# A change to a kernel

A Trainium2 kernel in raw Bass. Each change is traced through the code before it is run; then its result is given, and at the end why.

## The inputs

From the reference program:

~~~python
kernel_name = 'mk_sandwich_d1_jaxref_r4_190b6e'
_drawn_inputs = setup_inputs
def setup_inputs(seed: int=0):
    np.random.seed(seed)
    _w = jnp.asarray
    def _L0_attn_setup():
        import jax, jax.numpy as jnp
        import numpy as np
        H = 16
        def rotate_half(x):
            x1 = x[..., ::2]
            x2 = x[..., 1::2]
            return jnp.concatenate((-x2, x1), axis=-1)
        def rope_cache(n, hd):
            freqs = 10000.0 ** (-jnp.arange(0, hd, 2, dtype=jnp.float32) / hd)
            angles = jnp.arange(n, dtype=jnp.float32)[:, None] * freqs
            sin = jnp.sin(angles)
            cos = jnp.cos(angles)
            sin = jnp.stack([sin, sin], axis=-1).reshape(n, hd)
            cos = jnp.stack([cos, cos], axis=-1).reshape(n, hd)
            return (sin, cos)
        key = jax.random.key(seed)
        k1, k2, k3 = jax.random.split(key, 3)
        dim, inner = (256, 256)
        x = jax.random.normal(k1, (2, 512, dim), dtype=jnp.float32)
        w_qkv = jax.random.normal(k2, (dim, 3 * inner), dtype=jnp.float32) * dim ** (-0.5)
        w_out = jax.random.normal(k3, (inner, dim), dtype=jnp.float32) * inner ** (-0.5)
        b_out = jnp.zeros((dim,), dtype=jnp.float32)
        return {'x': x, 'w_qkv': w_qkv, 'w_out': w_out, 'b_out': b_out}
    _L0_attn_in = _L0_attn_setup()
    def _L0_ffn_setup():
        import jax, jax.numpy as jnp
        import numpy as np
        TOP_K = 2
        key = jax.random.key(seed)
        ks = jax.random.split(key, 7)
        B, L, D, H, E, S = (2, 512, 256, 128, 16, 512)
        s = lambda fan_in: (1.0 / np.sqrt(fan_in)).astype(np.float32)
        return {'x': jax.random.normal(ks[0], (B, L, D), jnp.float32), 'gate_w': jax.random.normal(ks[1], (E, D), jnp.float32) * s(D), 'w1': jax.random.normal(ks[2], (E, H, D), jnp.float32) * s(D), 'w2': jax.random.normal(ks[3], (E, D, H), jnp.float32) * s(H), 'sfc1': jax.random.normal(ks[4], (S, D), jnp.float32) * s(D), 'sfc2': jax.random.normal(ks[5], (S, D), jnp.float32) * s(D), 'sfc3': jax.random.normal(ks[6], (D, S), jnp.float32) * s(S)}
    _L0_ffn_in = _L0_ffn_setup()
    _d = {'L0_attn_x': _L0_attn_in['x'], 'L0_attn_w_qkv': _L0_attn_in['w_qkv'], 'L0_attn_w_out': _L0_attn_in['w_out'], 'L0_attn_b_out': _L0_attn_in['b_out'], 'L0_ffn_gate_w': _L0_ffn_in['gate_w'], 'L0_ffn_w1': _L0_ffn_in['w1'], 'L0_ffn_w2': _L0_ffn_in['w2'], 'L0_ffn_sfc1': _L0_ffn_in['sfc1'], 'L0_ffn_sfc2': _L0_ffn_in['sfc2'], 'L0_ffn_sfc3': _L0_ffn_in['sfc3']}
    _x0 = _d['L0_attn_x']
    _d['L0_attn_x'] = jax.random.normal(jax.random.fold_in(jax.random.key(seed), 1), (8, 512, 256), dtype=_x0.dtype)
    del _x0
    return _d
def setup_inputs(seed=0):
    import zlib
    import numpy as np
    out = dict(_drawn_inputs(seed))
    spreads = {'L0_attn_b_out': (0.0, 0.1)}
    factors = {}
    for name, (base, spread) in spreads.items():
        noise = np.random.default_rng([zlib.crc32(name.encode()), seed]).standard_normal(out[name].shape)
        drawn = base * np.exp(spread * noise) if base else spread * noise
        out[name] = jnp.asarray(drawn.astype(out[name].dtype))
    for name, factor in factors.items():
        out[name] = (out[name] * factor).astype(out[name].dtype)
    return out
~~~

## The kernel

This version passes the check below. Parts that the changes do not touch are left out, as marked.

~~~python
import math
import concourse.bass as bass
from concourse import mybir
from contextlib import ExitStack
B, N, D, H, HD = 8, 512, 256, 16, 16
P = 128
QT = N // P
DC = D // P
GH = 4
ROW = D + 2
PADS = 2 * B * N
NT = B * QT
E, HID = 16, 128
S = 512
SC = S // P
# ... lines 16 to 22 left out
CHUNKS = ALL // N + 2
NG = H // GH
NGT = B * NG
# ... lines 26 to 33 left out
def attention(nc, ctx, x_in, w_qkv, cos_in, sin_in, ident_in, turns, rows_in, split, later_weights, X, O_rows, ident, pad,
              banks, held_parts, qk, v_first, halves, norm_parts, ahead):
    def sb(name, shape, dt=F32):
        return ctx.enter_context(nc.sbuf_tensor(name, shape, dt))
    def sem(name):
        return ctx.enter_context(nc.semaphore(name))
    w_hi, w_lo, xt_hi, xt_lo = held_parts
    stats, meanvar, vareps, rstd = norm_parts
    cos = sb("cos", [P, QT, HD])
    sin = sb("sin", [P, QT, HD])
# ... lines 44 to 46 left out
    one_rows, zero_rows = chunk[0][0:HD, :], chunk_hi[0][0:HD, :].bitcast(F32)
    O = O_rows[:, :, 0:D]
    qk_raw = [sb(f"qk_raw{i}", [P, 2 * D]) for i in range(2)]
    scratch = sb("scratch", [P, QT * D])
    xn = scratch[:, :].rearrange("p (t d) -> p t d", d=D)
    rope_a, rope_b = scratch[:, 0:2 * D], scratch[:, 2 * D:4 * D]
    v_aug = [v_first, sb("v_aug1", [P, QT, H, 2 * HD])]
    turned_hi = [sb(f"turned_hi{k}", [P, N], F32R) for k in "qk"]
    turned_lo = [sb(f"turned_lo{k}", [P, N], F32R) for k in "qk"]
    q_st = [sb(f"q_st{i}", [P, 4, N], F32R) for i in range(3)]
    k_st = [sb(f"k_st{i}", [P, 4, N], F32R) for i in range(3)]
    probs_all = sb("probs", [P, 4, 2, N])
    probs = [[probs_all[:, 2 * k + p, :, :] for p in range(2)] for k in range(2)]
    w_raw = probs_all[:, 0:2, :, :].rearrange("p a b n -> p (a b n)")[:, 0:DC * 3 * D].rearrange("p (c n) -> p c n", c=DC)
    turned = turns[0:4 * N, :].rearrange("(j k c p a) d -> j k c p (a d)", j=2, k=2, c=2, a=2)
# ... lines 62 to 65 left out
    turned_av, o_blocks = sb("turned_av", [P, N]), sb("o_blocks", [P, N // 32, 32])
    rden = sb("rden", [P, N // 32])
    score, ring, av, misc = banks[0], banks[1:3], banks[3], banks[4]
    DOUBLE = NGT * 8 - 14
# ... lines 70 to 77 stand in the diff
        sem(x) for x in "var_done rstd_done xn_done xt_ps xth_done xtl_done".split())
    qk_ps, qk_out, v_ps, v_done, rope_part, rope_part_v, rope_sum, qk_done = (
        sem(x) for x in "qk_ps qk_out v_ps v_done rope_part rope_part_v rope_sum qk_done".split())
    turn_ps, high_done, low_done, nat_ps, max_done, nm_hi, nm_done = (
        sem(x) for x in "turn_ps high_done low_done nat_ps max_done nm_hi nm_done".split())
    mt_ps, mt_done, sc_ps, exp_done, av_ps, av_read, rden_done, on_done, o_done = (
        sem(x) for x in "mt_ps mt_done sc_ps exp_done av_ps av_read rden_done on_done o_done".split())
    chunk_high, chunk_low = (sem(x) for x in "chunk_high chunk_low".split())
    chunk_in, chunk_out = ([sem(f"{x}{i}") for i in range(2)] for x in ("chunk_in", "chunk_out"))
    stored, placed = ([sem(f"{x}{k}") for k in "qk"] for x in ("stored", "placed"))
    max_placed = [sem(f"max_placed{i}") for i in range(2)]
    x_v = x_in.rearrange("b (t p) d -> p (b t) d", p=P)
# ... lines 90 to 93 left out
    ROUNDS = [(G, r) for G in range(-5, NGT) for r in range(8)]
    TAIL = [(NGT, r) for r in range(4)]
    def natural_at(G, r):
        n = G * 8 + r + LEAD
        return (n // 8, n // 4 % 2, n % 4) if 0 <= n < NGT * 8 else None
    def av_at(G, r):
        if r % 2:
# ... lines 101 to 130 stand in the diff
            cols = slice(8 * half, 8 * half + 8)
            engine.tensor_tensor(heads(b)[:, :, cols], src[:, :, 1 - half::2],
                                 sin[:, t, cols].unsqueeze(1).broadcast_to([P, 2 * H, 8]), ALU.mult).then_inc(done, 1)
    def wait_placed(engine, J, kind):
        engine.wait_ge(placed[kind], 16 * 6 * (J + 1))
    def operands(G, p):
        return (st[G // 2 % 3][:, G % 2 * 2 + p, :] for st in (q_st, k_st))
# ... lines 138 to 143 stand in the diff
        sp.dma_start(ident[:, :], ident_in).then_inc(tables, 16)
        sp.dma_start(cos[:, :, :], cos_in.rearrange("(t p) d -> p t d", p=P)).then_inc(tables, 16)
        sp.dma_start(sin[:, :, :], sin_in.rearrange("(t p) d -> p t d", p=P)).then_inc(tables, 16)
        sp.dma_start(X[:, QT:2 * QT, :], x_v[:, QT:2 * QT, :]).then_inc(x_second, 16)
        experts_t, w_out, gate_t, b_out = later_weights
        split_v = split.rearrange("c p a k r -> c k p a r")
        def load_chunk(c):
# ... lines 151 to 154 left out
            elif c == CHUNKS - 2:
                heads = w_out.rearrange("(a g d) f -> g a d f", a=2, d=HD)
                for g in range(GH):
                    sp.dma_start(chunk[c % 2][32 * g:32 * g + 32, :], heads[g]).then_inc(chunk_in[c % 2], 16)
# ... lines 159 to 161 left out
        def store_chunk(c):
            sp.wait_ge(chunk_low, c + 1)
            for k, src in enumerate((chunk_hi[c % 2].bitcast(F32), chunk[c % 2])):
                sp.dma_start(split_v[c, k], src.rearrange("p (a r) -> p a r", r=P)).then_inc(chunk_out[c % 2], 16)
        def store(J, kind):
# ... lines 167 to 181 stand in the diff
                for a in range(2):
                    i = 2 * p + a
                    sp.dma_start(q_st[G // 2 % 3][64 * a + 48:64 * a + 50, G % 2 * 2 + p, :].bitcast(F32),
                                 max_rows[2 * QT * i:2 * QT * (i + 1), :].bitcast(F32)).then_inc(max_placed[G % 2], 16)
        sp.wait_ge(consts, 1)
        for i in range(3):
            for st, rows in ((q_st, zero_rows), (k_st, one_rows)):
                for a in range(2):
# ... lines 190 to 222 stand in the diff
                for i in range(2):
                    sp.wait_ge(chunk_out[i], 32 * (CHUNKS // 2))
                sp.wait_ge(v_ps, 2 * B)
                sp.wait_ge(turn_ps, 4 * B)
                sp.wait_ge(av_ps, (B - 1) * NG * QT)
                ahead["sync"](sp)
            if G == 0:
                sp.dma_start(rows_in[E * REGION:, :].rearrange("(s p) d -> p s d", p=P), pad[:, :].unsqueeze(1).broadcast_to([P, E, ROW])).then_inc(filled, 16)
        sp.wait_ge(filled, 16)
    def gpsimd_engine(pool):
# ... lines 233 to 241 left out
        def row_scale(b):
            pool.wait_ge(var_done, b + 1)
            if b > 0:
                pool.wait_ge(xn_done, b * QT)
# ... lines 246 to 260 stand in the diff
        def max_split(Gn):
            maxima = negmax[Gn % 2][:, :, :]
            part = lambda c: parts[:, :, c, :].rearrange("p i t -> p t i")
            pool.wait_ge(max_done, Gn * 8 + 8)
            if Gn > 0:
                pool.wait_ge(mt_ps, Gn)
            nc.gpsimd.tensor_copy(part_r[:, :, :], maxima).then_inc(nm_hi, 1)
            pool.wait_ge(nm_hi, Gn + 1)
            nc.gpsimd.tensor_copy(part(0), part_r[:, :, :].bitcast(F32)).then_inc(nm_done, 1)
            nc.gpsimd.tensor_tensor(part(1), maxima, part_r[:, :, :].bitcast(F32), ALU.subtract).then_inc(nm_done, 1)
        def chunk_rest(c):
            pool.wait_ge(chunk_high, c + 1)
# ... lines 273 to 291 stand in the diff
            if G % NG == 3 and b < B:
                rope_add(b, 0)
            if chunk_at(G - 1) is not None:
                chunk_rest(chunk_at(G - 1))
            if G % NG == 3 and b < B:
                for t in (1, 2):
                    rotated(b, t)
                    rope_add(b, t)
            ahead["gpsimd"](pool, G)
    def scalar_engine(act):
        def a_job(b, what, n, bank=misc):
            if what == "xt":
                act.wait_ge(xt_ps, b * DC + n + 1)
                if b > 0 and n == 0:
                    act.wait_ge(v_ps, b * 2)
                nc.scalar.copy(xt_hi[:, n, :], bank[:, :]).then_inc(xth_done, 1)
            if what == "qk":
                act.wait_ge(qk_ps, b * QT + n + 1)
                if b * QT + n > 1:
                    act.wait_ge(qk_done, b * QT + n - 1)
                nc.scalar.copy(qk_raw[n % 2][:, :], bank[:, :]).then_inc(qk_out, 1)
            if what == "v":
                act.wait_ge(v_ps, b * 2 + n + 1)
                if b > 1 and n == 0:
                    act.wait_ge(av_ps, (b - 1) * NG * QT)
                nc.scalar.copy(v_aug[b % 2][:, 2 * n:2 * n + 2, :, 0:HD].rearrange("p t h d -> p (t h) d"),
                               bank[:, :].rearrange("p (h d) -> p h d", d=HD)).then_inc(v_done, 1)
        def turned_high(J, kind, bank=misc):
            act.wait_ge(turn_ps, J * 2 + kind + 1)
            if J > 0:
                act.wait_ge(stored[kind], 32 * J)
            nc.scalar.copy(turned_hi[kind][:, :], bank[:, :]).then_inc(high_done, 1)
        def misc_job(what, Gm, p):
            if what == "turn":
                turned_high(Gm, p)
            elif what == "m":
                act.wait_ge(mt_ps, Gm + 1)
                if Gm > 0:
                    act.wait_ge(max_placed[(Gm - 1) % 2], 64 * ((Gm - 1) // 2 + 1))
                nc.scalar.copy(max_rows[:, :], misc[0:GH * 2 * QT, 0:P]).then_inc(mt_done, 1)
            else:
                a_job(Gm, what, p)
        def operand_done():
            act.wait_ge(v_ps, 2 * B)
            act.wait_ge(o_done, 2 * DC)
# ... lines 337 to 347 stand in the diff
                before = G * QT + r // 2 - 1
                if before > 0:
                    act.wait_ge(av_ps, before)
                for a in range(2):
                    act.wait_ge(sc_ps, R * 2 + a + 1)
                    nc.scalar.activation(probs[r // 2 % 2][r % 2][:, a, :], score_of(R)[:, a, :], ACT.Exp,
# ... lines 354 to 359 stand in the diff
                nc.scalar.copy(chunk_hi[c % 2], chunk[c % 2]).then_inc(chunk_high, 1)
            ahead["scalar"](act, G, r, operand_done)
    def vector_engine(dve):
        def norm_stats(b, t):
            dve.sem_inc(held, 1)
            nc.vector.bn_stats(stats[:, t, :], X[:, b * QT + t, :]).then_inc(stats_done, 1)
        def norm_aggregate(b):
            dve.wait_ge(stats_done, b * QT + QT)
            dve.sem_inc(held, 1)
# ... lines 369 to 372 left out
        def norm_apply(b, t):
            if t == 0:
                dve.wait_ge(rstd_done, b + 1)
                if b > 0:
                    dve.wait_ge(qk_done, b * QT)
                if b > 0:
                    dve.wait_ge(xt_ps, b * DC)
            nc.vector.tensor_scalar(xn[:, t, :], X[:, b * QT + t, :], meanvar[:, t, 0:1], rstd[:, t:t + 1],
                                    ALU.subtract, ALU.mult).then_inc(xn_done, 1)
        def xt_low(b, c, bank=misc):
            dve.wait_ge(xth_done, b * DC + c + 1)
            nc.vector.tensor_tensor(xt_lo[:, c, :], bank[:, :], xt_hi[:, c, :].bitcast(F32),
                                    ALU.subtract).then_inc(xtl_done, 1)
        def turned_low(J, kind, bank=misc):
            dve.wait_ge(high_done, J * 2 + kind + 1)
            nc.vector.tensor_tensor(turned_lo[kind][:, :], bank[:, :], turned_hi[kind][:, :].bitcast(F32),
                                    ALU.subtract).then_inc(low_done, 1)
        def row_max(Gn, p, t):
            dve.wait_ge(nat_ps, number(Gn, p, t) + 1)
            if t == 0 and p == 0 and Gn > 1:
                dve.wait_ge(nm_done, (Gn - 1) * 2)
            nc.vector.tensor_reduce(negmax[Gn % 2][:, t, 2 * p:2 * p + 2], ring[t % 2][:, :, :], AX.X, ALU.max,
                                    negate=True).then_inc(max_done, 1)
        def turn_values(Gn):
            dve.wait_ge(av_ps, Gn * QT + QT)
            if Gn > 0:
                dve.wait_ge(on_done, Gn)
            nc.vector.transpose(turned_av[:, :], av[:, :]).then_inc(av_read, 1)
            dve.wait_ge(av_read, Gn + 1)
            nc.vector.reciprocal(rden[:, :], turned_av[:, HD::2 * HD]).then_inc(rden_done, 1)
        def normalise(Gn):
            half = Gn % 2
            dve.wait_ge(rden_done, Gn + 1)
            if Gn > 1 and half == 0:
                dve.wait_ge(o_done, Gn // 2)
            nc.vector.tensor_tensor(
                o_blocks[:, :, half * HD:(half + 1) * HD],
                turned_av[:, :].rearrange("p (q j) -> p q j", j=2 * HD)[:, :, 0:HD],
                rden[:, :].unsqueeze(2).broadcast_to([P, N // 32, HD]), ALU.mult).then_inc(on_done, 1)
        def turn_back(Gn):
            b, c = Gn // NG, Gn % NG // 2
            dve.wait_ge(on_done, Gn + 1)
            if Gn == NGT - NG + 1:
                dve.wait_ge(chunk_out[1], 32 * (CHUNKS // 2))
            nc.vector.transpose(turned_rows(O, b, c), o_blocks[:, :, :].rearrange("p (a q) j -> p a (q j)", a=2)).then_inc(o_done, 1)
        dve.wait_ge(x_first, 16)
        for t in range(QT):
            norm_stats(0, t)
        norm_aggregate(0)
        dve.wait_ge(w_hi_done, 1)
        nc.vector.tensor_tensor(w_lo[:, :, :], w_raw[:, :, :], w_hi[:, :, :].bitcast(F32),
                                ALU.subtract).then_inc(w_split, 1)
# ... lines 425 to 449 stand in the diff
                xt_low(*before[1:])
            if before and before[0] == "turn":
                turned_low(*before[1:])
            if r == 1 and G > 0:
                turn_values(G - 1)
            if r == 2 and G > 0:
                normalise(G - 1)
            if r == 3 and G > 0 and G % 2 == 0:
                turn_back(G - 1)
# ... lines 459 to 465 stand in the diff
                norm_aggregate(norm_at(G))
            if norm_at(G) is not None and r == 7:
                for t in range(QT):
                    norm_apply(norm_at(G), t)
            ahead["vector"](dve, G, r)
    def tensor_engine(pe):
        def a_job(b, what, n, bank=misc):
            if what == "xt":
                if n == 0:
                    pe.wait_ge(xn_done, b * QT + QT)
                for t in range(QT):
                    last = nc.tensor.transpose(bank[:, t * P:(t + 1) * P], xn[:, t, n * P:(n + 1) * P], ident[:, :])
                last.then_inc(xt_ps, 1)
                return
            if what == "qk":
                if n == 0:
                    pe.wait_ge(xtl_done, b * DC + DC)
                tiles, cols, width = [n], slice(0, 2 * D), 2 * D
            else:
                tiles, cols, width = [2 * n, 2 * n + 1], slice(2 * D, 3 * D), D
            terms = [(k, t, c, x, w) for k, t in enumerate(tiles) for c in range(DC)
                     for x, w in ((xt_lo, w_hi), (xt_hi, w_lo), (xt_hi, w_hi))]
            for j, (k, t, c, x, w) in enumerate(terms):
                last = nc.tensor.matmul(bank[:, k * width:(k + 1) * width], x[:, c, t * P:(t + 1) * P], w[:, c, cols],
                                        start=j == 0, stop=j == len(terms) - 1, skip_group_check=True)
# ... lines 491 to 497 stand in the diff
                pe.wait_ge(low_done, Gm * 2 + n + 1)
            elif what == "m":
                pe.wait_ge(mt_done, Gm + 1)
# ... lines 501 to 507 stand in the diff
            b, half = J // 2, J % 2
            pe.wait_ge(qk_done, b * QT + QT)
            for t in range(QT):
                last = nc.tensor.transpose(bank[:, t * P:(t + 1) * P], qk[b % 2][:, t, (2 * kind + half) * P:(2 * kind + half + 1) * P],
                                           ident[:, :])
            last.then_inc(turn_ps, 1)
        def misc_job(job):
            what, Gm, p = job
            misc_free(job)
            if what == "turn":
                turn_job(Gm, p)
            elif what == "m":
                pe.wait_ge(nm_done, Gm * 2 + 2)
                nc.tensor.transpose(misc[0:GH * 2 * QT, 0:P], parts[:, :, :, :].rearrange("p i c t -> p (i c t)"),
                                    ident[:, :]).then_inc(mt_ps, 1)
            else:
                a_job(Gm, what, p)
        def natural_scores(Gn, p, t):
            if t == 0:
                for kind in range(2):
# ... lines 528 to 533 stand in the diff
                rows = slice(64 * a, 64 * a + 48)
                last = nc.tensor.matmul(half[:, a, :], q[rows, t * P:(t + 1) * P], k[rows, :],
                                        start=True, stop=True)
            last.then_inc(nat_ps, 1)
        def scores(G, p, kt, a):
            R = G * 8 + kt * 2 + p
            if kt == 0 and a == 0:
                pe.wait_ge(max_placed[G % 2], 64 * (G // 2 + 1))
            if R == DOUBLE + 1:
                pe.wait_ge(max_done, NGT * 8 - 1)
            elif R > DOUBLE:
# ... lines 545 to 550 stand in the diff
        def attend(G, kt):
            b, g = G // NG, G % NG
            pe.wait_ge(exp_done, G * 16 + kt * 4 + 4)
# ... lines 554 to 560 stand in the diff
                pe.wait_ge(v_done, b * 2 + 2)
            for i in range(GH):
                last = nc.tensor.matmul(av[32 * i:32 * i + 32, :], v_aug[b % 2][:, kt, g * GH + i, :],
                                        probs[kt % 2][i // 2][:, i % 2, :], start=kt == 0, stop=kt == QT - 1)
            last.then_inc(av_ps, 1)
# ... lines 566 to 584 stand in the diff
            if natural_at(G, r):
                natural_scores(*natural_at(G, r))
            if 0 <= G < NGT:
                scores(G, r % 2, r // 2, 1)
            if av_at(G, r):
# ... lines 590 to 595 stand in the diff
def run_block(nc, sync=None, gpsimd=None, scalar=None, vector=None, tensor=None):
    with nc.Block() as block:
        if sync:
            block.sync(sync)
# ... lines 600 to 607 left out
def products(nc, out_ap, pieces, first=True, last=True):
    n = 3 * len(pieces)
    terms = [pair for st, mv in pieces for pair in ((st[1], mv[0]), (st[0], mv[1]), (st[0], mv[0]))]
    for k, (a, b) in enumerate(terms):
# ... lines 612 to 617 left out
def feed_forward(nc, ctx, iota_in, upper_in, split, rows_in, rows_out, out, X, O_rows, ident, pad, before):
    def sb(name, shape, dt=F32):
        return ctx.enter_context(nc.sbuf_tensor(name, shape, dt))
    def sem(name):
        return ctx.enter_context(nc.semaphore(name))
# ... lines 623 to 633 left out
    with ExitStack() as for_attention:
        qk = [for_attention.enter_context(nc.sbuf_tensor(f"qk{i}", [P, QT, 2 * D], F32)) for i in range(2)]
        v_first = for_attention.enter_context(nc.sbuf_tensor("v_aug0", [P, QT, H, 2 * HD], F32))
# ... lines 637 to 639 left out
    banks += [ctx.enter_context(nc.psum_tensor(x, [P, N], F32)) for x in ("av", "misc")]
# ... lines 641 to 643 left out
    ring, bank_y = ([banks[i][:, h, :] for h in range(2)] for i in (1, 2))
    bank_a, bank_g = (banks[0][:, h, :] for h in range(2))
    bank_s = [banks[3][:, :], banks[4][:, :]]
    split_v = split.rearrange("c p a k r -> p c a k r")
    def part(T, c0, n):
        return [T[:, c0 // P:(c0 + n) // P, k, :].rearrange("p a r -> p (a r)") if n == P else
                T[:, c0 // P:(c0 + n) // P, k, :] for k in range(2)]
    weight = lambda c0, n: part(shared, c0 - S1, n)
    whole_of = lambda T: T[:, :, :, :].rearrange("p (c a) k r -> p c a k r", a=SC).bitcast(F32)
    asem = lambda name: sem("a_" + name)
    tr_s, hi_s, lo_s, a_s, g_s, silu_s, h_s, hh_s, hl_s, y_s, kept_s = (
        sem("shared_" + x) for x in "tr hi lo a g silu h hh hl y kept".split())
    sums_s, ag_s, var_s, pow_s, nmr_s, z_s, held = (sem("norm_" + x) for x in "sums ag var pow nmr z held".split())
    ROWS = [0, 2, 4, 6, 7, 1, 3, 5]
    EARLY = 5
    small_in, shared_in, consts_in, consts, masks, set_s = (asem(x) for x in "small_in shared_in consts_in consts masks set".split())
    oh_s, ol_s, proj_s, z1_s, x2_s, xt_s, xh_s, xl_s = (
        asem(x) for x in "oh ol proj z1 x2 xt xh xl".split())
    gate_s, lt_s, lg_s, gap_s, ratio_s, taken_s, route_s, both_s, wts_s, rank_s, slot_s = (
        asem(x) for x in "gate lt lg gap ratio taken route both wts rank slot".split())
    first_rows, copied, scattered = ([asem(f"{x}{i}") for i in range(2)] for x in ("first_rows", "copied", "scattered"))
    total_s, summed_s, table_s, end_s, inverse_s, counts_s, turned_s, zeroed, weights_in = (
        asem(x) for x in "total summed table end inverse counts turned zeroed weights_in".split())
    WO, GW, BIAS = 0, DC * D, DC * D + DC * P
    LAST = B + 1
    def ring_jobs():
        order = []
        for s in range(LAST + 1):
            order += [("rank", s - 2, 0), *[("xt", s - 1, c) for c in range(DC)], ("gate", s - 1, 0), ("l", s - 1, 0)]
        return [job for job in order if live(job[1])] + [("total", 0, 0), ("turn", 0, 0)]
    RING = {job: n for n, job in enumerate(ring_jobs())}
    RING_AT = ring_jobs()
# ... lines 676 to 683 left out
    def operand_free(engine, b):
        if b == B - 1:
            engine.wait_ge(proj_s, 2 * B)
        else:
            if b > 1:
                engine.wait_ge(gate_s, b - 1)
            if b % 2 == 0 and b > 0:
                engine.wait_ge(g_s, b // 2 * SC)
    def ring_free(pe, job):
# ... lines 693 to 695 left out
        kind, b, c = RING_AT[n - 2]
# ... lines 697 to 704 left out
    def turn(pe, b):
# ... lines 706 to 711 left out
                last = nc.tensor.transpose(ring_of(("xt", b, c))[:, t * P:(t + 1) * P], O[:, b * QT + t, c * P:(c + 1) * P], ident[:, :])
# ... lines 713 to 761 left out
    def high(act, b):
        for c in range(DC):
# ... lines 764 to 766 left out
            nc.scalar.copy(operand(b)[0][:, c, :], ring_of(("xt", b, c))[:, :]).then_inc(xh_s, 1)
# ... lines 768 to 772 left out
    def low(dve, b):
        hi, lo = operand(b)
        for c in range(DC):
            dve.wait_ge(xh_s, b * DC + c + 1)
            nc.vector.tensor_tensor(lo[:, c, :], ring_of(("xt", b, c))[:, :], hi[:, c, :].bitcast(F32), ALU.subtract).then_inc(xl_s, 1)
    def statistics(dve, s, i, source, to):
        n = 2 * s + i
        dve.sem_inc(held, 1)
# ... lines 781 to 785 left out
        dve.sem_inc(held, 1)
# ... lines 787 to 793 left out
    def residual_rows(dve, s):
        dve.wait_ge(pow_s, s + 1)
        for t in range(QT):
            nc.vector.scalar_tensor_tensor(X[:, s * QT + t, :], bank_y[t // 2][:, t % 2 * D:(t % 2 + 1) * D], rstd[:, t:t + 1],
                                           X[:, s * QT + t, :], ALU.mult, ALU.add).then_inc(z1_s, 1)
# ... lines 799 to 853 left out
    with ExitStack() as sub:
        sbt = lambda name, shape, dt=F32: sub.enter_context(nc.sbuf_tensor("a_" + name, shape, dt))
        upper = sbt("upper", [P, P])[:, :]
        iota = sbt("iota", [P, E])
        places = sbt("places", [P, NT + 1])
# ... lines 859 to 877 left out
        def sync(sp):
# ... lines 879 to 881 left out
            for b in range(B):
# ... lines 883 to 889 left out
                for i in range(2):
# ... lines 891 to 893 left out
                    sp.dma_start(second_rows[i][:, :, 0:D], O[:, t:t + 2, :]).then_inc(copied[i], 16)
                    sp.dma_start(second_rows[i][:, :, D:ROW], extra[:, t:t + 2, :]).then_inc(copied[i], 16)
# ... lines 896 to 903 left out
        def gpsimd(pool):
# ... lines 905 to 909 left out
            def scatter(b, i, k):
# ... lines 911 to 918 left out
                if k == 1:
                    pool.wait_ge(copied[i], 32 * (b + 1))
# ... lines 921 to 937 left out
        def scalar(act):
# ... lines 939 to 948 left out
            def keep(i):
                b = ROWS[i]
                act.wait_ge(y_s, i * SC + SC)
                for h in range(2):
                    act.wait_ge(first_rows[h], 32 * (b + 1))
                    act.wait_ge(copied[h], 32 * (b + 1))
# ... lines 955 to 988 left out
        def vector(dve):
# ... lines 990 to 996 left out
            def best_two(b):
                bank_l = ring_of(("l", b, 0))
                dve.wait_ge(lg_s, b + 1)
                dve.sem_inc(held, 1)
# ... lines 1001 to 1020 left out
            def count(b):
# ... lines 1022 to 1025 left out
                nc.vector.tensor_reduce(counted[:, :], window[b % 2][:, :, :].bitcast(F32).rearrange("p w e -> p e w"),
                                        AX.X, ALU.add).then_inc(summed_s, 1)
# ... lines 1028 to 1037 left out
            def slot_rows(b):
# ... lines 1039 to 1046 left out
                nc.vector.tensor_reduce(slots[:, :], chosen[:, :, :], AX.X, ALU.add).then_inc(table_s, 1)
# ... lines 1048 to 1059 left out
            def ends():
# ... lines 1061 to 1064 left out
                for i, shift in enumerate((1, 2, 4, 8)):
                    src, to = end[i % 2], end[1 - i % 2]
# ... lines 1067 to 1076 left out
            def tables():
                dve.wait_ge(turned_s, 1)
                nc.vector.tensor_copy(tables_i[:, :], ring_of(("turn", 0, 0))[0:2, 0:TILES]).then_inc(counts_s, 1)
            nc.vector.memset(window[0][:, 0, :].bitcast(F32), 0.0).then_inc(summed_s, 1)
            dve.wait_ge(consts, 3)
            nc.vector.tensor_copy(places[:, :], numbers[:, :]).then_inc(set_s, 1)
# ... lines 1083 to 1121 left out
        def tensor(pe):
            def gate(b):
# ... lines 1124 to 1128 left out
                products(nc, ring_of(("gate", b, 0))[:, :], [(part(small, GW + c * P, P), (hi[:, c, :], lo[:, c, :])) for c in range(DC)]).then_inc(gate_s, 1)
# ... lines 1130 to 1151 left out
            def first(m):
# ... lines 1153 to 1156 left out
                turned = [(hi[:, c, :], lo[:, c, :]) for c in range(DC)]
# ... lines 1158 to 1160 left out
                products(nc, bank_a[:, :], [(weight(S1 + c * S + n * P, P), turned[c]) for c in range(DC)]).then_inc(a_s, 1)
                if m > 0:
                    pe.wait_ge(h_s, m)
                products(nc, bank_g[:, :], [(weight(S2 + c * S + n * P, P), turned[c]) for c in range(DC)]).then_inc(g_s, 1)
# ... lines 1165 to 1198 left out
            nc.tensor.transpose(ring_of(("turn", 0, 0))[0:2, 0:P], owner[:, :], ident[:, :]).then_inc(turned_s, 1)
# ... lines 1200 to 1204 left out
    with ExitStack() as sub:
        sbt = lambda name, shape, dt=F32: sub.enter_context(nc.sbuf_tensor("m_" + name, shape, dt))
# ... lines 1207 to 1210 left out
        xt_s, xhi_s, xlo_s, mh_s, pre_s, msilu_s, gt_s, ghi_s, glo_s, my_s, scaled_s = (
            msem(x) for x in "xt xhi xlo h pre silu gt ghi glo y scaled".split())
        x_out, added, pair_s, whole_s, res_s, last_out, shifted = (msem(x) for x in "x_out added pair whole res last_out shifted".split())
# ... lines 1214 to 1244 left out
        def all_sent(engine):
            for i in range(LOADS):
                engine.wait_ge(sent[i], sends(i))
        def sync(sp):
# ... lines 1249 to 1258 left out
            for b in ROWS[:ADDED]:
                sp.dma_start(out_v[b], tiles(X, b)).then_inc(x_out, 16)
# ... lines 1261 to 1266 left out
            for j in range(ADDED, B):
                for h in range(2):
                    at = ROWS[j] * QT + 2 * h
                    sp.wait_ge(res_s, 2 * (j - ADDED) + h + 1)
                    sp.dma_start(out_v[ROWS[j]][:, 2 * h:2 * h + 2, :], X[:, at:at + 2, :]).then_inc(last_out, 16)
# ... lines 1272 to 1364 left out
        def vector(dve):
# ... lines 1366 to 1393 left out
            def statistics(j):
                n = 2 * B + j
                dve.wait_ge(whole_s, j + 1 + j // (B - 1))
                dve.sem_inc(held, 1)
# ... lines 1398 to 1400 left out
                dve.sem_inc(held, 1)
# ... lines 1402 to 1414 left out
            def residual(j):
                for h in range(2):
                    at = ROWS[j] * QT + 2 * h
                    dve.wait_ge(z_s, j * QT + 2 * h + 2)
                    nc.vector.tensor_tensor(X[:, at:at + 2, :], X[:, at:at + 2, :], O[:, at:at + 2, :], ALU.add).then_inc(res_s, 1)
# ... lines 1420 to 1453 left out
        def tensor(pe):
# ... lines 1455 to 1466 left out
            def first(m):
                n = m % SC
                turned = [(t_hi[:, c, :], t_lo[:, c, :]) for c in range(DC)]
# ... lines 1470 to 1542 left out
def transformer_layer(nc, x, w_qkv, w_out, b_out, gate_t, experts_t, cos, sin, ident_in, iota,
                      upper, steps, rows128, rows_in, rows_out, out):
    with ExitStack() as ctx:
        X = ctx.enter_context(nc.sbuf_tensor("X", [P, NT, D], F32))
# ... lines 1547 to 1550 left out
        split = nc.dram_tensor("split", (CHUNKS, P, SC, 2, P), F32, kind="Internal").ap()
# ... lines 1552 to 1601 left out
~~~

## The check

Each version is built for the chip and then run in the instruction-level simulator with its race detector on. The run must end, and the outputs must be finite and agree with the reference within bounds. A version can fail by a data race, a semaphore race, a deadlock, NaN or inf, wrong values, a read of memory that it has not written, or a refusal by the build. The simulator fills memory that was never written with NaN and refuses most reads of bytes that still belong to an earlier tile. The race detector takes semaphore waits and drains, with what follows from them, as order. Queue order serves between TensorE's matmuls and transposes, except in the row-tile case below; on another engine it does not order a compute instruction's write after an earlier compute instruction's read, whatever the distance. It also counts as data races, when nothing orders them, two engines on one PSUM bank and 32-partition quadrant, reads included; two matmuls from different row tiles of one tiling mode into one bank and quadrant; and two Pool instructions in which different Q7 cores both read or both write the same 16 partitions, the cores being counted from each operand's start partition. A wait on an engine's compute instruction covers its earlier compute instructions. Most reads of SBUF or PSUM bytes last written under another tensor's name are refused, padding included.

## Change 1, to the kernel above

~~~diff
--- before.py
+++ after.py
@@ -70,8 +70,8 @@
     def score_of(R):
         return ring[0] if R > DOUBLE and R % 2 else score
     held = sem("held")
-    filled, x_first, x_second, x_rest, w_loaded, tables = (
-        sem(x) for x in "filled x_first x_second x_rest w_loaded tables".split())
+    filled, x_first, x_second, x_third, x_rest, w_loaded, tables = (
+        sem(x) for x in "filled x_first x_second x_third x_rest w_loaded tables".split())
     w_hi_done, w_split, consts, rows_set, ones_v, stats_done, aggr_done = (
         sem(x) for x in "w_hi_done w_split consts rows_set ones_v stats_done aggr_done".split())
     var_done, rstd_done, xn_done, xt_ps, xth_done, xtl_done = (
@@ -101,30 +101,35 @@
             return None
         Ga, kt = (G, r // 2 - 1) if r else (G - 1, QT - 1)
         return (Ga, kt) if 0 <= Ga < NGT else None
-    A_JOBS = [("xt", 0), ("xt", 1), ("qk", 0), ("qk", 1), ("qk", 2), ("v", 0), ("qk", 3), ("v", 1), ("turn", 0), ("turn", 1)]
-    FIRST = {(-2, 5): ("turn", 1, 0), (-1, 0): ("turn", 1, 1)}
+    places = [misc[:, :], av[:, :], score[:, 0, :], score[:, 1, :], *(ring[i][:, a, :] for i in range(2) for a in range(2))]
+    AHEAD_OF_ROUNDS = [
+        ("xt", 0, 0, 0), ("xt", 0, 1, 1), ("qk", 0, 0, 2), ("qk", 0, 1, 3), ("qk", 0, 2, 4), ("qk", 0, 3, 5), ("v", 0, 0, 0), ("v", 0, 1, 1),
+        ("turn", 0, 0, 6), ("turn", 0, 1, 7), ("xt", 1, 0, 0), ("xt", 1, 1, 1), ("turn", 1, 0, 4), ("turn", 1, 1, 5),
+        ("qk", 1, 0, 2), ("qk", 1, 1, 3), ("qk", 1, 2, 0), ("qk", 1, 3, 1)]
+    LAST_AHEAD = (-2, 3)
+    FIRST_BY_VECTOR = (1, 2, 3)
+    def copied(b, t):
+        return b * QT + t + 1 - len(FIRST_BY_VECTOR) * min(b, 1)
     STEADY = {(0, 1): ("v", 4, 0), (0, 5): ("v", 4, 1), (0, 7): ("turn", 4, 0), (1, 1): ("turn", 3, 1), (1, 5): ("xt", 7, 0),
               (1, 7): ("xt", 7, 1), (2, 1): ("turn", 2, 2), (2, 5): ("turn", 2, 3), (2, 7): ("qk", 6, 0), (3, 1): ("qk", 5, 1),
               (3, 5): ("qk", 5, 2), (3, 7): ("qk", 5, 3)}
     def misc_at(G, r):
         if r == 3:
             return ("m", G + 1, 0) if 0 <= G + 1 < NGT else None
-        if (G, r) in FIRST:
-            return FIRST[G, r]
         if (G % NG, r) not in STEADY:
             return None
         what, ahead, n = STEADY[G % NG, r]
         b = (G + ahead) // NG
-        if not 1 <= b < B:
+        if not 1 <= b < B or b == 1 and what in ("xt", "qk"):
             return None
         return (what, 2 * b + n // 2, n % 2) if what == "turn" else (what, b, n)
     MISC = [(G, r, misc_at(G, r)) for G, r in ROUNDS if misc_at(G, r)]
     MISC_BEFORE = {now[2]: before[2] for before, now in zip(MISC, MISC[1:])}
     def number(Gn, p, t):
         return Gn * 8 + p * 4 + t
-    def rope_products(engine, t, a, b, done):
+    def rope_products(engine, t, raw, a, b, done):
         heads = lambda x: x.rearrange("p (h d) -> p h d", d=HD)
-        src = heads(qk_raw[t % 2][:, :])
+        src = heads(raw)
         c = cos[:, t, :].unsqueeze(1).broadcast_to([P, 2 * H, HD])
         engine.tensor_tensor(heads(a), src, c, ALU.mult).then_inc(done, 1)
         for half in range(2):
@@ -138,6 +143,15 @@
     def norm_at(G):
         b = (G + 8) // NG
         return b if G % NG == 0 and 2 <= b < B else None
+    def place(engine, J, kind):
+        engine.wait_ge(stored[kind], 32 * (J + 1))
+        if J >= 3:
+            engine.wait_ge(sc_ps, (J - 3) * 32 + 32)
+        st = (q_st, k_st)[kind][J % 3]
+        for off, part in ((0, 0), (16, 1 - kind), (32, kind)):
+            heads = turned[J % 2, kind, part].rearrange("(h a d) n -> a d h n", a=2, d=HD)
+            for a in range(2):
+                engine.dma_start(st[64 * a + off:64 * a + off + HD, :, :].bitcast(F32), heads[a]).then_inc(placed[kind], 16)
     def sync_engine(sp):
         sp.dma_start(X[:, 0:QT, :], x_v[:, 0:QT, :]).then_inc(x_first, 16)
         sp.dma_start(w_raw[:, :, :], w_v).then_inc(w_loaded, 16)
@@ -167,15 +181,6 @@
             for part, (src, done) in enumerate(((turned_hi, high_done), (turned_lo, low_done))):
                 sp.wait_ge(done, J * 2 + kind + 1)
                 sp.dma_start(turned[J % 2, kind, part], src[kind][:, :].bitcast(F32)).then_inc(stored[kind], 16)
-        def place(J, kind):
-            sp.wait_ge(stored[kind], 32 * (J + 1))
-            if J >= 3:
-                sp.wait_ge(sc_ps, (J - 3) * 32 + 32)
-            st = (q_st, k_st)[kind][J % 3]
-            for off, part in ((0, 0), (16, 1 - kind), (32, kind)):
-                heads = turned[J % 2, kind, part].rearrange("(h a d) n -> a d h n", a=2, d=HD)
-                for a in range(2):
-                    sp.dma_start(st[64 * a + off:64 * a + off + HD, :, :].bitcast(F32), heads[a]).then_inc(placed[kind], 16)
         def place_maxima(G):
             sp.wait_ge(mt_done, G + 1)
             for p in range(2):
@@ -190,33 +195,38 @@
                     sp.dma_start(st[i][64 * a + 48:64 * a + 64, :, :].bitcast(F32),
                                  rows.unsqueeze(1).broadcast_to([HD, 4, N])).then_inc(rows_set, 16)
         sp.wait_ge(rows_set, 16 * 12)
-        for J in range(2):
-            for kind in range(2):
-                store(J, kind)
-            for kind in range(2):
-                place(J, kind)
-            if J == 0:
-                for b in range(2, B):
-                    sp.dma_start(X[:, b * QT:(b + 1) * QT, :], x_v[:, b * QT:(b + 1) * QT, :]).then_inc(x_rest, 16)
+        for b in range(2, 5):
+            sp.dma_start(X[:, b * QT:(b + 1) * QT, :], x_v[:, b * QT:(b + 1) * QT, :]).then_inc(x_third, 16)
+        for kind in range(2):
+            store(0, kind)
+        place(sp, 0, 0)
+        for kind in range(2):
+            store(1, kind)
+        place(sp, 1, 0)
+        wait_placed(sp, 0, 1)
+        place(sp, 1, 1)
         for G in range(-1, NGT):
             turn, b = G % NG, (G + NG) // NG
             if turn == 1 and 1 <= b < B:
                 store(2 * b, 1)
-                place(2 * b, 0)
+                place(sp, 2 * b, 0)
             if turn == 2 and 1 <= b < B:
                 store(2 * b + 1, 0)
             if 0 <= G + 1 < NGT:
                 place_maxima(G + 1)
+            if G == -1:
+                for b in range(5, B):
+                    sp.dma_start(X[:, b * QT:(b + 1) * QT, :], x_v[:, b * QT:(b + 1) * QT, :]).then_inc(x_rest, 16)
             if turn == 1 and 1 <= b < B:
-                place(2 * b, 1)
+                place(sp, 2 * b, 1)
             if chunk_at(G - 1) is not None:
                 store_chunk(chunk_at(G - 1))
             if chunk_at(G) is not None:
                 load_chunk(chunk_at(G))
             if turn == 2 and 1 <= b < B:
                 store(2 * b + 1, 1)
-                place(2 * b + 1, 0)
-                place(2 * b + 1, 1)
+                place(sp, 2 * b + 1, 0)
+                place(sp, 2 * b + 1, 1)
             if turn == 0 and 1 <= b < B:
                 store(2 * b, 0)
             if G == NGT - 4:
@@ -246,15 +256,15 @@
             nc.gpsimd.tensor_tensor(rstd[:, :], vareps[:, :], halves[:, :], ALU.pow).then_inc(rstd_done, 1)
         def rotated(b, t):
             n = b * QT + t
-            pool.wait_ge(qk_out, n + 1)
+            pool.wait_ge(qk_out, copied(b, t))
             if n > 0:
                 pool.wait_ge(qk_done, n)
             if b > 1 and t == 0:
                 pool.wait_ge(turn_ps, (b - 1) * QT)
             if t == 0 and b > 0:
                 pool.wait_ge(xt_ps, (b + 1) * DC)
-            rope_products(nc.gpsimd, t, rope_a, rope_b, rope_part)
-        def rope_add(b, t, elsewhere=2):
+            rope_products(nc.gpsimd, t, qk_raw[t % 2][:, :], rope_a, rope_b, rope_part)
+        def rope_add(b, t, elsewhere=len(FIRST_BY_VECTOR)):
             n = b * QT + t
             pool.wait_ge(rope_part, (n - elsewhere) * 3 + 3)
             nc.gpsimd.tensor_tensor(qk[b % 2][:, t, :], rope_a, rope_b, ALU.add).then_inc(qk_done, 1)
@@ -273,19 +283,23 @@
             nc.gpsimd.tensor_tensor(chunk[c % 2], chunk[c % 2], chunk_hi[c % 2].bitcast(F32), ALU.subtract).then_inc(chunk_low, 1)
         pool.wait_ge(tables, 48)
         row_scale(0)
-        for t in (0, 2):
-            rotated(0, t)
-            rope_add(0, t, t // 2)
+        rotated(0, 0)
+        rope_add(0, 0, 0)
         row_scale(1)
-        for G in range(-1, NGT):
+        for t in range(QT):
+            if t == QT - 1:
+                max_split(0)
+            rotated(1, t)
+            rope_add(1, t)
+        for G in range(NGT):
             b = (G + 6) // NG
             if G % NG == 3 and b < B:
                 rotated(b, 0)
-            if G % NG == 0 and 1 <= G // NG + 1 < B:
+            if G % NG == 0 and 2 <= G // NG + 1 < B:
                 rotated(G // NG + 1, 3)
             if 0 <= G + 1 < NGT:
                 max_split(G + 1)
-            if G % NG == 0 and 1 <= G // NG + 1 < B:
+            if G % NG == 0 and 2 <= G // NG + 1 < B:
                 rope_add(G // NG + 1, 3)
             if norm_at(G) is not None:
                 row_scale(norm_at(G))
@@ -337,11 +351,13 @@
         act.wait_ge(w_loaded, 16)
         nc.scalar.copy(w_hi[:, :, :], w_raw[:, :, :]).then_inc(w_hi_done, 1)
         act.wait_ge(ones_v, 1)
-        for job, (what, n) in enumerate(A_JOBS):
+        for what, b, n, place_of in AHEAD_OF_ROUNDS[:-1]:
             if what == "turn":
-                turned_high(0, n, (misc, av)[job % 2])
-            else:
-                a_job(0, what, n, (misc, av)[job % 2])
+                if (b, n) == (1, 0):
+                    place(act, 0, 1)
+                turned_high(b, n, places[place_of])
+            elif what != "qk" or b > 0 or n not in FIRST_BY_VECTOR:
+                a_job(b, what, n, places[place_of])
         for G, r in ROUNDS:
             if G >= 0:
                 R = G * 8 + r
@@ -354,6 +370,9 @@
                                          scale=HD ** -0.5).then_inc(exp_done, 1)
             if misc_at(G, r):
                 misc_job(*misc_at(G, r))
+            if (G, r) == (-1, 3):
+                what, b, n, place_of = AHEAD_OF_ROUNDS[-1]
+                a_job(b, what, n, places[place_of])
             if r == 2 and chunk_at(G - 1) is not None:
                 c = chunk_at(G - 1)
                 act.wait_ge(chunk_in[c % 2], 16 * (c // 2 + 1 + (0, 3, 1)[max(c - CHUNKS + 3, 0)]))
@@ -425,25 +444,30 @@
         for t in range(QT):
             norm_apply(0, t)
         for c in range(DC):
-            xt_low(0, c, (misc, av)[c])
+            xt_low(0, c, places[c])
         dve.wait_ge(x_second, 16)
         for t in range(QT):
             norm_stats(1, t)
         norm_aggregate(1)
         dve.wait_ge(tables, 48)
-        for t in (1, 3):
-            dve.wait_ge(qk_out, t + 1)
-            pa, pb = (probs[1][0][:, i, :] for i in range(2))
-            rope_products(nc.vector, t, pa, pb, rope_part_v)
-            dve.wait_ge(rope_part_v, (t // 2 + 1) * 3)
+        for i, t in enumerate(FIRST_BY_VECTOR):
+            dve.wait_ge(qk_ps, t + 1)
+            if i > 1:
+                dve.wait_ge(rope_sum, i - 1)
+            pa, pb = (probs[1][i % 2][:, k, :] for k in range(2))
+            rope_products(nc.vector, t, places[2 + t], pa, pb, rope_part_v)
+            dve.wait_ge(rope_part_v, i * 3 + 3)
             nc.vector.tensor_tensor(qk[0][:, t, :], pa, pb, ALU.add).then_inc(rope_sum, 1)
-            dve.wait_ge(rope_sum, t // 2 + 1)
-            dve.wait_ge(qk_done, t)
-            dve.sem_inc(qk_done, 1)
-        for kind in range(2):
-            turned_low(0, kind, (misc, av)[kind])
+        dve.wait_ge(rope_sum, len(FIRST_BY_VECTOR))
+        dve.wait_ge(qk_done, 1)
+        dve.sem_inc(qk_done, len(FIRST_BY_VECTOR))
         for t in range(QT):
             norm_apply(1, t)
+        for what, J, n, place_of in AHEAD_OF_ROUNDS[DC:]:
+            if what == "xt":
+                xt_low(J, n, places[place_of])
+            if what == "turn":
+                turned_low(J, n, places[place_of])
         for G, r in ROUNDS + TAIL:
             before = misc_at(G, r - 1) if r else misc_at(G - 1, 7)
             if before and before[0] == "xt":
@@ -459,7 +483,9 @@
             if natural_at(G, r):
                 row_max(*natural_at(G, r))
             if norm_at(G) == 2 and r == 0:
-                dve.wait_ge(x_rest, 16 * (B - 2))
+                dve.wait_ge(x_third, 16 * 3)
+            if norm_at(G) == 5 and r == 0:
+                dve.wait_ge(x_rest, 16 * (B - 5))
             if norm_at(G) is not None and r < 4:
                 norm_stats(norm_at(G), r)
             if norm_at(G) is not None and r == 4:
@@ -491,7 +517,7 @@
             last.then_inc(qk_ps if what == "qk" else v_ps, 1)
         def misc_free(job):
             if job not in MISC_BEFORE:
-                pe.wait_ge(low_done, 1)
+                pe.wait_ge(qk_out, copied(1, 2))
                 return
             what, Gm, n = MISC_BEFORE[job]
             if what == "turn":
@@ -501,7 +527,7 @@
             elif what == "xt":
                 pe.wait_ge(xtl_done, Gm * DC + n + 1)
             elif what == "qk":
-                pe.wait_ge(qk_out, Gm * QT + n + 1)
+                pe.wait_ge(qk_out, copied(Gm, n))
             else:
                 pe.wait_ge(v_done, Gm * 2 + n + 1)
         def turn_job(J, kind, bank=misc):
@@ -528,6 +554,8 @@
                     wait_placed(pe, Gn // 2, kind)
             if number(Gn, p, t) > 1:
                 pe.wait_ge(max_done, number(Gn, p, t) - 1)
+            elif number(Gn, p, t) == 0:
+                pe.wait_ge(low_done, 4)
             q, k = operands(Gn, p)
             half = ring[t % 2]
             for a in range(2):
@@ -545,6 +573,8 @@
                 pe.wait_ge(exp_done, R * 2 - 3 + a)
             elif R > 0:
                 pe.wait_ge(exp_done, R * 2 - 1 + a)
+            elif a == 0:
+                pe.wait_ge(qk_out, copied(1, 1))
             q, k = operands(G, p)
             rows = slice(64 * a, 64 * a + 64)
             nc.tensor.matmul(score_of(R)[:, a, :], k[rows, kt * P:(kt + 1) * P], q[rows, :], start=True, stop=True).then_inc(sc_ps, 1)
@@ -554,7 +584,7 @@
             if kt == 0:
                 pe.wait_ge(v_done, b * 2 + 1)
                 if G == 0:
-                    pe.wait_ge(low_done, 2)
+                    pe.wait_ge(qk_out, copied(1, 3))
                 if G > 0:
                     pe.wait_ge(av_read, G)
             if kt == QT // 2:
@@ -566,19 +596,17 @@
         pe.wait_ge(w_hi_done, 1)
         pe.wait_ge(tables, 48)
         pe.wait_ge(xn_done, QT)
-        read_out = {"xt": xtl_done, "qk": qk_out, "v": v_done}
-        for job, (what, n) in enumerate(A_JOBS):
-            if job == DC:
+        def job_ahead(what, b, n, place_of):
+            if what == "qk" and b == 0 and n == 0:
                 pe.wait_ge(w_split, 1)
-                pe.wait_ge(xtl_done, DC)
-            elif job > DC:
-                what_before, n_before = A_JOBS[job - 2]
-                if what_before != "xt":
-                    pe.wait_ge(read_out[what_before], n_before + 1)
+            if what == "xt" and b == 1:
+                pe.wait_ge(v_done, n + 1)
             if what == "turn":
-                turn_job(0, n, (misc, av)[job % 2])
+                turn_job(b, n, places[place_of])
             else:
-                a_job(0, what, n, (misc, av)[job % 2])
+                a_job(b, what, n, places[place_of])
+        for job in AHEAD_OF_ROUNDS[:-1]:
+            job_ahead(*job)
         for G, r in ROUNDS:
             if 0 <= G < NGT:
                 scores(G, r % 2, r // 2, 0)
@@ -590,6 +618,8 @@
                 attend(*av_at(G, r))
             if misc_at(G, r):
                 misc_job(misc_at(G, r))
+            if (G, r) == LAST_AHEAD:
+                job_ahead(*AHEAD_OF_ROUNDS[-1])
             ahead["tensor"](pe, G, r, lambda: pe.wait_ge(max_done, NGT * 8))
         attend(NGT - 1, QT - 1)
     return sync_engine, gpsimd_engine, scalar_engine, vector_engine, tensor_engine
~~~

### Trace

1. The diff in order.
- Semaphores: `x_third` is new.
- `AHEAD_OF_ROUNDS` replaces `A_JOBS`/`FIRST`; `places` names eight PSUM banks (misc, av, score 0/1, ring[0] 0/1, ring[1] 0/1). `copied` counts `qk_out` with three copies fewer. `misc_at` drops xt/qk of batch 1.
- `rope_products` takes its source. `place` takes an engine.
- Sync: x loads split; prologue order is store(0,*), place(0,0), store(1,*), place(1,0), `wait_placed(sp, 0, 1)`, place(1,1).
- Pool: batch 0 t=0 and all of batch 1 come before the rounds.
- Scalar: jobs use `places`, and it issues `place(act, 0, 1)`.
- Vector: t=1,2,3 read PSUM directly. `qk_done` is raised by 3.
- Tensor: new waits in `misc_free`, `natural_scores`, `scores`, `attend`; `job_ahead`; the last qk job at (-2,3).

2. Do the qk_out counts agree? Scalar copies (0,0), then (1,0), (1,1), (1,2), (1,3): values 1 to 5. `copied(0,0)`=1 and `copied(1,t)`=t+2, so 2,3,4,5. `copied(2,0)`=6. The counts match.

3. Does `qk_done` still count tiles? Pool raises 1. Vector waits `rope_sum` 3 and `qk_done` 1, then adds 3, giving 4. Pool's next additions follow `qk_done` 4 in `rotated(1,0)`. Scalar at (1,0) waits 3, met only by the jump to 4. `rope_part`: n=4 waits (4-3)*3+3=6, after 3 from t=0 and 3 more. It holds.

4. Vector's scratch: i=0 uses probs[1][0], i=1 probs[1][1], i=2 probs[1][0] after `rope_sum` 1. w_raw lies in probs_all[:, 0:2], the other half. The sources are places 3,4,5 for t=1,2,3, with PSUM on one input and SBUF tables on the other. Legal and ordered by `qk_ps`.

5. PSUM reuse. v(0,0) and v(0,1) in misc and av follow `xtl_done` 2. xt(1,n) waits `v_done` n+1, after the scalar read. turn(1,0) in place 4 and turn(1,1) in place 5 wait `qk_done` 4, which follows Vector's reads. qk(1,0) in place 2 follows the scalar copy (0,0), covered by `v_done`. qk(1,1) in place 3 is covered by `qk_done` 4. qk(1,2) and qk(1,3) in places 0 and 1 follow `xtl_done` 4. All are closed.

6. Banks on entry to the rounds. natural 0 waits `low_done` 4, covering both ring banks' turns. scores R=0 waits `qk_out` 3, so both score halves are read. The first misc job, m of G=0 at (-1,3), waits 4, so misc is read. attend(0,0) waits 5, so av is read. No conflict here.

7. scratch and xn: norm_apply(1) waits `qk_done` 4, after Pool's rope_add(0,0). rotated(1,0) waits `xt_ps` 4 before overwriting xn. xt_hi of batch 1 waits `v_ps` 2, and xt_low follows it. Closed.

8. Could the start deadlock? Scalar at place(act,0,1) waits stored[1] 32, from sync store(0,1), which needs `high_done` 2 and `low_done` 2. Scalar's two copies come earlier, and Vector's turned_low(0,*) precedes xt_low(1,*). Pool runs max_split(0) before rotated(1,3); it needs `max_done` 8, which needs natural scores, `low_done` 4 and placed J=0. Scalar's (1,3) copy waits `qk_done` 6, from rope_add(1,1), before max_split. No cycle.

9. Loads of X: sync puts 3 transfers on `x_third` and Vector waits 48 at norm_at 2. The later three go on `x_rest`, with a wait of 48 at norm_at 5. Each wait takes its semaphore's full total, so no partial count exists.

10. Can wait_placed for J=0 be met by J=1's increments? place gives six DMAs of 16, so placed[kind] goes 0 to 96 for J=0 and 192 for J=1. `natural_scores` waits placed[0] >= 96 and placed[1] >= 96 before group 0. The value of LEAD is left out. For the m job at (-1,3), all eight natural scores of group 0 must be issued by (-1,2), so LEAD >= 13 and natural 0 is at or before (-2,3).

11. Before the change, turn(1,0) was the misc job at (-2,5), behind natural 0 on the tensor queue. store(1,*) needs its `high_done`, so place(1,*) followed the tensor wait for 96. Steady state has the same shape: with LEAD 13, natural of group 4b starts at (4b-2,3), while turn(2b+1,1) at (4b-2,5) releases place(2b+1,0). That order came from the job placement that this change removes.

12. Now turn(1,0) and turn(1,1) are in `AHEAD_OF_ROUNDS`, before any natural score. Kind 1: `wait_placed(sp, 0, 1)` stands before place(sp,1,1), so 96 is complete before more arrive. place(act,0,1)'s wait on stored[1] 32 is clean too, since store(1,1) needs `high_done` 4, raised by scalar afterwards.

13. Kind 0: sync issues six DMAs of place(0,0), then store(1,0), store(1,1), then place(1,0). The waits between are `high_done` 3/4, `low_done` 3/4 and stored[0] 64. Is any of them behind placed[0] 96? `high_done` 3 follows scalar's place(act,0,1), which waits only on stored[1]. `low_done` 3 comes from Vector, with no wait on placed. stored[0] counts writes to DRAM. The tensor turn waits `qk_done`. None is behind it.

14. So twelve DMAs can be in flight on placed[0] while the tensor engine waits for 96. Both sets leave the sync queue. The Trainium skill's DMA page states completion is not FIFO per issuing engine and warns that two DMAs in flight sharing one semaphore can let a wait pass early. Then 96 does not prove q_st[0] has landed: a mixture of J=0 and J=1 increments can meet it. In ordinary timing place(0,0) ends far earlier, so values would probably be right; the order is missing, though.

15. Ranking: the arithmetic, banks and progress close. The remaining fault is the placed[0] wait in natural 0, which different increments can meet. Unread q_st[0] bytes would be its data-race side, but the ambiguous wait comes first. Doubt remains over whether the detector orders completions from one sync queue. The forecast is a semaphore race.

Verdict before the run: it fails with a semaphore race (chance of passing: 36 in 100).

### Result

The version passed the check. It also gave the right result on a Trainium2 chip.

## Why change 1 passed

A near version failed with a semaphore race:

~~~text
SemaphoreRace: SP (I-106) increments semaphore 212:placedk from 96 to 112 and is not ordered after PE (I-4207)'s wait for it >= 96, which can be met by Activation (I-1259) (incremented it to 16), Activation (I-1260) (incremented it to 32), Activation (I-1261) (incremented it to 48), Activation (I-1262) (incremented it to 64), Activation (I-1263) (incremented it to 80), Activation (I-1264) (incremented it to 96) and also by Activation (I-1260) (incremented it to 32), Activation (I-1261) (incremented it to 48), Activation (I-1262) (incremented it to 64), Activation (I-1263) (incremented it to 80), Activation (I-1264) (incremented it to 96) and this update: on hardware the wait may pass after e [cut]
~~~

From that version to this one:

~~~diff
--- before.py
+++ after.py
@@ -203,6 +203,7 @@
         for kind in range(2):
             store(1, kind)
-        for kind in range(2):
-            place(sp, 1, kind)
+        place(sp, 1, 0)
+        wait_placed(sp, 0, 1)
+        place(sp, 1, 1)
         for G in range(-1, NGT):
             turn, b = G % NG, (G + NG) // NG
~~~

The riskiest place is `placed[1]`. Its first six increments come from `place(act, 0, 1)` and the next six from sync's `place(sp, 1, 1)`, while TensorE waits for 96. The passing version puts `wait_placed(sp, 0, 1)`, a wait for 16 * 6 = 96, before the second set. The near version lacked it, and its message names this pair: SP raises `placedk` from 96 to 112, unordered after PE's wait that Activation's six increments can meet.

`placed[0]` needs no such line. Both sets are issued by sync, and `place(sp, 1, 0)` first waits `stored[0]` for 32 * 2 = 64. `store(1, 0)` is issued after `place(sp, 0, 0)`, and its two copies are 128 partitions on both sides. By the Trainium skill's DMA page each therefore uses all 16 engines, and each engine's increment is a strongly ordered write landing after that engine's earlier writes. So 64 implies that `place(sp, 0, 0)` has landed and `placed[0]` stands at 96 before the next six are issued.

That rule is the skill page's; that the detector applies it is likely, but no output shows it. Activation's transfers sit in another queue. Each DMA engine serves its queues in turn, so those transfers need not be among the writes that come before sync's increment, and sync's stores give no such guarantee for them.

The trace in hindsight. The forecast was wrong. Steps 13 and 14 went wrong, and step 15 took its remaining fault from them. Step 13 dismissed `stored[0]` as one that "counts writes to DRAM", and step 14 concluded "So twelve DMAs can be in flight on placed[0]". It was assumed that only a wait on `placed[0]` could order the sets. The printed `engine.wait_ge(stored[kind], 32 * (J + 1))`, the order place(0,0), store(1,0), place(1,0), and the 128-partition shape of `turned_hi` against `turned` would have shown the order through the strongly ordered increment. Step 14 cited the page's "not FIFO" warning but not that rule; its k = 1 example does not fit full 16-engine stores.

Step 12 closed kind 1 correctly, with the line whose removal fails.

Step 10's bound is off by one: TensorE issues `natural_scores` before `misc_job` in a round, so the eighth score may be issued in (-1,3), giving LEAD >= 12. Step 11's order under the old job placement holds with LEAD 12 as well, since natural 0 then falls at (-2,4), still before (-2,5). Losing that order did no harm for `placed[0]`, because the wait on `stored[0]` supplies one; for `placed[1]` the line `wait_placed(sp, 0, 1)` does.

To carry over. When DMAs that raise one semaphore move to a second issuing engine, check that the first set's full count is waited for before the other engine issues its set, or that its set is ordered after the wait that counts the first. For sets from one queue, look also for a completed 16-engine DMA issued between them, whose strongly ordered increments cover the earlier set if that set's DMAs use all 16 engines too.
